# A change to a kernel

A Trainium2 kernel in raw Bass. Each change is traced through the code before it is run; then its result is given, and at the end why.

## The inputs

From the reference program:

~~~python
kernel_name = 'mk_sandwich_d2_jaxref_r8_f634f7'
~~~

The reference program's inputs, by name, type and shape:

~~~text
L0_attn_x: float32 [2, 512, 256]
L0_attn_rms_w: float32 [256]
L0_attn_wq: float32 [256, 256]
L0_attn_bq: float32 [256]
L0_attn_wk: float32 [256, 256]
L0_attn_bk: float32 [256]
L0_attn_wv: float32 [256, 256]
L0_attn_bv: float32 [256]
L0_attn_wo: float32 [256, 256]
L0_attn_bo: float32 [256]
L0_ffn_router_w: float32 [8, 256]
L0_ffn_down_w: float32 [8, 16, 256]
L0_ffn_up_w: float32 [8, 256, 16]
L1_attn_wq: float32 [256, 256]
L1_attn_wk: float32 [256, 256]
L1_attn_wv: float32 [256, 256]
L1_attn_wo: float32 [256, 256]
L1_attn_lq1: float32 [32]
L1_attn_lk1: float32 [32]
L1_attn_lq2: float32 [32]
L1_attn_lk2: float32 [32]
L1_ffn_router_w: float32 [256, 64]
L1_ffn_router_bias: float32 [64]
L1_ffn_wg: float32 [64, 256, 64]
L1_ffn_wu: float32 [64, 256, 64]
L1_ffn_wd: float32 [64, 64, 256]
L1_ffn_swg: float32 [2, 256, 256]
L1_ffn_swu: float32 [2, 256, 256]
L1_ffn_swd: float32 [2, 256, 256]
~~~

## The kernel

This version passes the check below. Parts that the changes do not touch are left out, as marked.

~~~python
from contextlib import ExitStack
import numpy as np
import concourse.bass as bass
from concourse import mybir
P = 128
B, S, D = 2, 512, 256
TOK = B * S
NT = TOK // P
TB = S // P
KT = D // P
HEADS0, HD0 = 16, 16
ROT = HD0 // 2
MAPS = 16
HEADS1, HD1 = 8, 32
HH = HD1 // 2
E0, I0 = 8, 16
E1, F1, TOPK1 = 64, 64, 4
SH, HS = 2, 256
EPS = 1e-5
RMS_EPS1 = 1.1920929e-07
LAMBDA_INIT = 0.2
NEG = -1.0e30
SLOT = (32, 64)
GROUPS = (4, 8)
CHUNKS = ((0,), (1, 3), (2,))
OFF = {0: 0, 1: 0, 3: S - P, 2: 0}
WIDTH = tuple(max(OFF[j] + S - P * j for j in tiles) for tiles in CHUNKS)
NCH = len(CHUNKS)
QSTEPS = 2 * NCH
QUADS = MAPS // 4
PSLOTS = 4
STEPS = QUADS * QSTEPS
WEIGH_AT = (5, 7, 8)
SUM_AT, TAKE_AT = 9, 10
LAST_STEP = STEPS - QSTEPS + TAKE_AT
NORMS = [(0, 0), (0, 1)] + [(k, b) for b in (0, 1) for k in (1, 2, 3, 4)] + \
        [(k, b) for b in (0, 1) for k in (5, 6)] + [(7, 0), (7, 1)]
TURNS = [(0, 0), (0, 1)] + [(k, b) for b in (0, 1) for k in (1, 2)] + [(3, 0), (3, 1)]
MAX_BANKS = 3
TURN_AT = ((9, 3), (17, 2), (25, 1), (26, 0))
MAX_STEPS = 27
def max_beside_ops():
    ops, narrow = [], 0
    for step in range(MAX_STEPS):
        free = 2 - 2 * (step % 2)
        if step < STEPS:
            tile, n = TB - 1 - step // 8, step % 8
            ops += [(step, "max", tile, 4 * (n // 2) + free + a) for a in range(2)]
            if step % 3 == 2:
                ops += [(step, "max", 0, 2 * narrow + a) for a in range(2)]
                narrow += 1
        ops += [(step, "turn", tile, None) for at, tile in TURN_AT if at == step]
    return ops
BESIDE = max_beside_ops()
LAST_HEAD = {tile: max(k for k, op in enumerate(BESIDE) if op[1:3] == ("max", tile)) for tile in range(TB)}
MAX_NO = [sum(op[1] == "max" for op in BESIDE[:k]) for k in range(len(BESIDE))]
TURN_NO = [sum(op[1] == "turn" for op in BESIDE[:k]) for k in range(len(BESIDE))]
# ... lines 58 to 62 left out
SHARED_AT = {OUT1 + TB: (0, 1), ROUTE + 1: (2,)}
SILU_AT = {NORM6: (0, 1), ROUTED_EXP: (2,)}
LATE = 6
LEFT = 4
NSB = SH * HS // P
PAIRS = E1 // 2
NTILE = -(-(TOK * TOPK1 + PAIRS * (P - 1)) // P // 8) * 8
U = 8
LAG_GU, LAG_TA, LAG_D = 1, 3, 5
NBODY = NTILE // U
MAGIC = 12582912.0
# ... lines 74 to 95 left out
def build(nc, x, rms_w, wqkv0, bqkv0, wo0, bo0, wrd0, up0, wqkv1, wo1, lvec, router1, rbias1, wgu1, wd1,
# ... lines 97 to 99 left out
    ALU, ACT, AX = mybir.AluOpType, mybir.ActivationFunctionType, mybir.AxisListType
    ctx = ExitStack()
    with ctx:
        def sb(name, shape, dt=f32):
            return ctx.enter_context(nc.sbuf_tensor(name, shape, dt))
        def at(name, offset, shape, dt):
            return nc.alloc_sbuf_tensor_at(name, shape, dt, offset=offset)
        def sem(name):
            return ctx.enter_context(nc.semaphore(name))
        X = sb("X", [P, NT, D])
        H = sb("H", [P, NT, D])
        XN = sb("XN", [P, NT, D])
        XT = sb("XT", [P, B, KT, S])
        QK = sb("QK", [P, 2, 2 * D])
        RA = sb("RA", [P, 2 * D])
        RB = sb("RB", [P, 2 * D])
# ... lines 116 to 120 left out
        base = nc.lookup_mloc(arena).addr
        QT = at("QT", base, [P, B, 8, S], f32r)
        KTr = at("KTr", base + 4 * 8192, [P, B, 8, S], f32r)
        PR = at("PR", base + 8 * 8192, [P, PSLOTS, 4, S], f32)
        RT = arena[:, 4 * 4096:4 * 4096 + D]
        MASKQ = XN[:, TB:TB + 2, :].rearrange("p t c -> p (t c)")
        MSK = [XN[:, 2 * r:2 * r + 2, :].rearrange("p t c -> p (t c)") for r in range(2)]
        WGU = arena[:, 0:E1 * KT * P]
        WD = arena[:, E1 * KT * P:E1 * KT * P + E1 // 2 * D]
        VA = sb("VA", [P, NT, HEADS0, 32])
        V1 = VA[:, :, :, :].rearrange("p t h c -> p t (h c)")[:, :, 0:D]
        OT = sb("OT", [P, 4, S])
        ones32 = sb("ones32", [P, 32])
        ident = sb("ident", [P, P])
        rope_sb = sb("rope_sb", [P, TB, 4, ROT])
        wq_sb = sb("wq_sb", [P, KT, 3 * D])
# ... lines 137 to 151 left out
        rr = sb("rr", [P, NT])
        mx = sb("mx", [P, NT, HEADS0])
        ss = sb("ss", [P, 2, 32])
        rs1 = sb("rs1", [P, 2, 32])
        den = sb("den", [P, 2, HEADS0])
        lgs = sb("lgs", [P, TB, E1])
        shl = sb("shl", [P, TB, E1])
# ... lines 159 to 166 left out
        NA, NB = KP0[:, 0, :], KP0[:, 1, :]
        q0 = QP0[:, :, :, :].rearrange("p b t c -> p (b t c)")
        XG = q0[:, 0:U * D].rearrange("p (r c) -> p r c", r=U)
        XGT = q0[:, U * D:U * D + 4 * D].rearrange("p (r c) -> p r c", r=4)
        Y = q0[:, U * D + 4 * D:U * D + 8 * D].rearrange("p (r c) -> p r c", r=4)
        kf = KP0[:, :, :].rearrange("p r c -> p (r c)")
        A = kf[:, 0:4 * P].rearrange("p (r c) -> p r c", r=4)
        AT = kf[:, 4 * P:8 * P].rearrange("p (r c) -> p r c", r=4)
        SG = RB[:, :].rearrange("p (r c) -> p r c", r=4)
        vf = VA[:, :, :, :].rearrange("p t h c -> p (t h c)")
        halfv = NT * TOPK1 * E1 // 2
        OHB = [vf[:, 2 * b * halfv:(2 * b + 1) * halfv].rearrange("p (t k e) -> p t k e", t=TB, k=TOPK1)
               for b in range(B)]
        PRDB = [vf[:, (2 * b + 1) * halfv:(2 * b + 2) * halfv].rearrange("p (t k e) -> p t k e", t=TB, k=TOPK1)
                for b in range(B)]
        NC = NT * TOPK1
        LO1 = [vf[:, (2 * b + 1) * halfv:(2 * b + 2) * halfv].bitcast(f16).rearrange("p (n c) -> p n c", n=NC // 2)
               for b in range(B)]
        HI1 = wq_sb[:, :, :].rearrange("p k c -> p (k c)").bitcast(f16).rearrange(
            "p (n c) -> p n c", n=NC)
        WSGU = q0[:, U * D:U * D + 8 * D].rearrange("p (n c) -> p n c", n=NSB)
        WSD = QK[:, :, :].rearrange("p a c -> p (a c)").rearrange("p (n c) -> p n c", n=NSB)
        SACT = [[OT[:, 2 * n + h, :] if n < 2 else
                 XN[:, 4 * h + 2 * (n - 2):4 * h + 2 * (n - 1), :].rearrange("p a c -> p (a c)") for h in range(B)]
                for n in range(NSB)]
        MKF = kf[:, 4 * P:8 * P].rearrange("p (t e) -> p t e", e=E1)
        MK = sb("MK", [P, NT, E1], bf16)
        before = sb("before", [P, P], bf16)
        onesb = sb("onesb", [P, P], bf16)
        ones64 = sb("ones64", [P, E1])
        iota16 = sb("iota16", [P, P], f16)
        iotaf = RA[:, P:2 * P]
        tokid = sb("tokid", [P, NT])
        tile_no = sb("tile_no", [P, 1])
        count2, slots2, upto, past, step2 = (bqkv_sb[:, PAIRS * a:PAIRS * (a + 1)] for a in range(5))
        slot0 = bqkv_sb[:, 5 * PAIRS:7 * PAIRS].rearrange("p (g a) -> p g a", a=2)
        slot8 = sb("slot8", [P, NT, 8])
        hi = sb("hi", [P, NC])
        lo = sb("lo", [P, NC])
        wk = sb("wk", [P, NC])
        wsum = sb("wsum", [P, 2 * NT])
# ... lines 208 to 215 left out
        TABG = sb("TABG", [1, NTILE + 2 * U], i32)
        TABW = sb("TABW", [1, NTILE + 2 * U], i32)
        PSUM = ctx.enter_context(nc.psum_tensor("PSUM", [P, 8, 512], f32))
        def bank(n, k=1):
            return PSUM[:, n:n + k, :].rearrange("p a c -> p (a c)")
        s_ld = sem("s_ld")
        s_x0 = sem("s_x0")
        s_x = sem("s_x")
        s_id = sem("s_id")
        s_wc = sem("s_wc")
        s_w0 = sem("s_w0")
        s_w1 = sem("s_w1")
        s_w1o = sem("s_w1o")
        s_dv = sem("s_dv")
        s_ac = sem("s_ac")
        s_fill = sem("s_fill")
        s_pool = sem("s_pool")
        s_const = sem("s_const")
        s_mask = sem("s_mask")
        s_mk = sem("s_mk")
        s_var = sem("s_var")
        s_rstd = sem("s_rstd")
        s_msq = sem("s_msq")
        s_rr = sem("s_rr")
        s_xn = sem("s_xn")
        s_xtps = sem("s_xtps")
        s_xt = sem("s_xt")
        s_qkv = sem("s_qkv")
        s_qkve = sem("s_qkve")
        s_ss = sem("s_ss")
        s_rs1 = sem("s_rs1")
        s_ro = sem("s_ro")
# ... lines 248 to 251 left out
        s_tev = sem("s_tev")
        s_mps = sem("s_mps")
        s_mrd = sem("s_mrd")
        s_neg = sem("s_neg")
        s_rqps = sem("s_rqps")
# ... lines 257 to 321 left out
        block = ctx.enter_context(nc.Block())
        def slot(l, m):
            if l == 0:
                return m // 4, 32 * (m % 4)
            head, part = m // 2, m % 2
            return 2 * (head // 2) + part, 64 * (head % 2)
        def tunits(l):
            return [(a, 4 * n) for a in (0, 1) for n in range(GROUPS[l] // 4)]
        MUNITS = [(i, n) for i in range(TB) for n in range(HEADS0)]
        def max_ops(step):
            return [(k, kind, tile, head) for k, (at, kind, tile, head) in enumerate(BESIDE) if at == step]
        def max_bank(k):
            return bank(5 + k % MAX_BANKS)
        def weigh_bank(b, q):
            return bank(4 + q % 2 if b else 4)
        def turn_bank(c, n):
            return bank(6 + n)
        def project_banks0(c):
            return (2, 3) if c == 1 else (4, 5)
        def norm_no(k, b):
            return NORMS.index((k, b)) + 1
        def turn_no(k, b):
            return TURNS.index((k, b)) + 1
        def map_of(l, n):
            q, c = n // 4, n % 4
            return n if l == 0 else 2 * (4 * (q // 2) + c) + q % 2
        def high_parts(sc, did, settle, qp, kp, rq, rk, d):
            did(sc.activation(qp[:, :, 0:d].bitcast(f32r), rq, ACT.Copy))
            did(sc.activation(kp[:, :, 0:d].bitcast(f32r), rk, ACT.Copy))
            did(sc.activation(qp[:, :, d:2 * d].bitcast(f32r), rq, ACT.Copy))
            did(sc.activation(kp[:, :, 2 * d:3 * d].bitcast(f32r), rk, ACT.Copy), s_hi)
        def high_parts1(sc, did, qp, kp, rq, rk, d):
            did(sc.activation(qp[:, :, 0:d].bitcast(f32r), rq, ACT.Copy))
            did(sc.activation(kp[:, :, 0:d].bitcast(f32r), rk, ACT.Copy), s_hi)
        def more_high_parts1(dv, did, qp, kp, rq, rk, d):
            did(dv.tensor_copy(qp[:, :, d:2 * d].bitcast(f32r), rq))
            did(dv.tensor_copy(kp[:, :, 2 * d:3 * d].bitcast(f32r), rk), s_hi2)
        def low_parts(pool, qp, kp, rq, rk, d):
            pool.tensor_tensor(qp[:, :, 2 * d:3 * d], rq, qp[:, :, 0:d], ALU.subtract)
            pool.tensor_tensor(kp[:, :, d:2 * d], rk, kp[:, :, 0:d], ALU.subtract).then_inc(s_pad, 1)
        def parts0(c):
            qp = QP0[:, c // TB, c % TB, :].rearrange("p (h c) -> p h c", c=32)
            kp = KP0[:, c % 2, :].rearrange("p (h c) -> p h c", c=32)
            ra = QK[:, 1, c % 2 * D:(c % 2 + 1) * D].rearrange("p (h f) -> p h f", f=ROT)
            return qp, kp, ra[:, 0:16, :], ra[:, 16:32, :], ROT
        def parts1(c):
            qp = QKP1[:, c % 2, 1, :].rearrange("p (h c) -> p h c", c=64)
            kp = QKP1[:, c % 2, 0, :].rearrange("p (h c) -> p h c", c=64)
            q16 = QK[:, c % 2, :].rearrange("p (m d) -> p m d", d=HH)
            return qp, kp, q16[:, 0:16, :], q16[:, 16:32, :], HH
        def at_step(step):
            q, r = divmod(step, QSTEPS)
            return q, r // 2, r % 2
        def weighs_at(step):
            for r, chunk in zip(WEIGH_AT, range(NCH)):
                q, rest = divmod(step - r, QSTEPS)
                if not rest and 0 <= q < QUADS:
                    return q, chunk
            return None
        def quad_at(step, at):
            q, rest = divmod(step - at, QSTEPS)
            return q if not rest and 0 <= q < QUADS else None
        def weighed(at, q):
            return NCH * (QUADS * at + q + 1)
        @block.sync
        def _(sp):
            sp.dma_start(X[:, 0:TB, :], x[0:S, :].rearrange("(t p) d -> p t d", p=P)).then_inc(s_x0, 16)
            sp.dma_start(ident[:, :], ident_in).then_inc(s_id, 16)
            sp.dma_start(X[:, TB:NT, :], x[S:TOK, :].rearrange("(t p) d -> p t d", p=P)).then_inc(s_x, 16)
            sp.dma_start(rms_sb[:, :], rms_w).then_inc(s_wc, 16)
            sp.dma_start(wq_sb[:, :, :], wqkv0.rearrange("(k p) n -> p k n", p=P)).then_inc(s_wc, 16)
            sp.dma_start(bqkv_sb[:, :], bqkv0.partition_broadcast(P)).then_inc(s_wc, 16)
            sp.dma_start(rope_sb[:, :, :, :], rope).then_inc(s_wc, 16)
            sp.dma_start(bo_sb[:, :], bo0.partition_broadcast(P)).then_inc(s_w0, 16)
            sp.dma_start(wo_sb[:, :, :], wo0.rearrange("(k p) n -> p k n", p=P)).then_inc(s_w0, 16)
            sp.dma_start(wrd_sb[:, :, :], wrd0.rearrange("(k p) n -> p k n", p=P)).then_inc(s_w0, 16)
            sp.dma_start(up_sb[:, :], up0).then_inc(s_w0, 16)
            sp.dma_start(RA[:, 0:P], before_in).then_inc(s_ld, 16)
            sp.dma_start(lv_sb[:, :, :].rearrange("p a c -> p (a c)"), lvec.partition_broadcast(P)).then_inc(s_ld, 16)
            sp.dma_start(r1_sb[:, :, :], router1.rearrange("(k p) n -> p k n", p=P)).then_inc(s_ld, 16)
            sp.dma_start(rb_sb[:, :], rbias1.partition_broadcast(P)).then_inc(s_ld, 16)
            sp.wait_ge(s_xtps, B)
            sp.dma_start(MASKQ, mask_in).then_inc(s_mask, 16)
            sp.wait_ge(s_qkv, NT)
            sp.dma_start(wq_sb[:, :, :], wqkv1.rearrange("(k p) n -> p k n", p=P)).then_inc(s_w1, 16)
            sp.wait_ge(s_wo, NT // 2)
            sp.dma_start(wo_sb[:, :, :], wo1.rearrange("(k p) n -> p k n", p=P)).then_inc(s_w1o, 16)
            sp.wait_ge(s_tps, 2 * NT + 4 * NT)
            sp.dma_start(WSGU, wsgu.rearrange("n p c -> p n c")).then_inc(s_ws, 16)
            sp.dma_start(WSD, wsd.rearrange("n p c -> p n c")).then_inc(s_ws, 16)
            sp.wait_ge(s_pv, weighed(3, QUADS - 1))
            for n in range(4):
                e = slice(8 * n, 8 * (n + 1))
                sp.dma_start(WGU[:, n * 4096:(n + 1) * 4096].rearrange("p (e c) -> p e c", e=8),
                             wgu1[e, :, :].rearrange("e p c -> p e c")).then_inc(s_wgu, 16)
            sp.wait_ge(s_xn, turn_no(3, 0))
            sp.dma_start(h_dram[0:S, :].rearrange("(t p) d -> p t d", p=P), XN[:, 0:TB, :]).then_inc(s_hd[0], 16)
            sp.wait_ge(s_xn, turn_no(3, 1))
            sp.dma_start(h_dram[S:TOK, :].rearrange("(t p) d -> p t d", p=P), XN[:, TB:NT, :]).then_inc(s_hd[1], 16)
            for n in range(2):
                sp.dma_start(WD[:, n * 4096:(n + 1) * 4096].rearrange("p (e c) -> p e c", e=16),
                             wd1[16 * n:16 * (n + 1), :, :].rearrange("e p c -> p e c")).then_inc(s_wd, 16)
            def store(i, m, row):
                sp.wait_ge(s_ye, i + 1)
                sp.dma_start(row, Y[:, m % 4, :]).then_inc(s_st[m % 4], 16)
            y_rows = y_dram.rearrange("(j m p) d -> j m p d", m=U, p=P)
            with sp.Fori(0, NBODY) as j:
                for m in range(U):
                    store(U * j + m, m, y_rows[bass.ds(j, 1), m].rearrange("a p d -> (a p) d"))
            sp.wait_ge(s_gup, NTILE)
            for r in range(4):
                sp.wait_ge(s_st[r], 16 * NTILE // 4)
            sp.dma_start(WSGU[:, LATE - NSB:NSB, :], wsgu[LATE - NSB:NSB].rearrange("n p c -> p n c")).then_inc(s_ws2, 16)
            sp.wait_ge(s_fin, 1)
            sp.dma_start(out[0:S, :].rearrange("(t p) d -> p t d", p=P), X[:, 0:TB, :]).then_inc(s_out, 16)
            for i in range(TB):
                sp.wait_ge(s_tfin, i + 1)
                sp.dma_start(out[S + i * P:S + (i + 1) * P, :], X[:, TB + i, :]).then_inc(s_out, 16)
            sp.wait_ge(s_out, 16 * (1 + TB))
        @block.gpsimd
        def _(pool):
            pool.memset(VA[:, :, :, :], 0.0).then_inc(s_fill, 1)
            pool.memset(KP0[:, :, :], 0.0).then_inc(s_fill, 1)
            pool.memset(QP0[:, :, :, :], 0.0)
            pool.wait_ge(s_fill, 2)
            pool.memset(VA[:, :, :, HD0:HD0 + 1], 1.0)
            pool.memset(KP0[:, :, :].rearrange("p r (h c) -> p r h c", c=32)[:, :, :, 3 * ROT:3 * ROT + 2], 1.0).then_inc(s_pool, 1)
            pool.iota(iota_f[:, :], [[1, E1]], base=0, channel_multiplier=0,
                      allow_small_or_imprecise_dtypes=True)
            pool.iota(iotaf[:, :], [[1, P]], base=1, channel_multiplier=0,
                      allow_small_or_imprecise_dtypes=True)
            pool.iota(tokid[:, :], [[P, NT]], base=-TOK, channel_multiplier=1,
                      allow_small_or_imprecise_dtypes=True)
            pool.iota(spread[:, :], [[1, 1]], base=-TOK, channel_multiplier=TOK // P,
                      allow_small_or_imprecise_dtypes=True)
            pool.iota(next_slot[:, :], [[1, 1]], base=1, channel_multiplier=P,
                      allow_small_or_imprecise_dtypes=True)
            pool.iota(tile_no[:, :], [[1, 1]], base=0, channel_multiplier=1,
                      allow_small_or_imprecise_dtypes=True).then_inc(s_pool, 1)
            for c in range(NT):
                pool.wait_ge(s_hi, c + 1)
                low_parts(pool, *parts0(c))
            def keep_past(l, b, step):
                at = 2 * l + b
                q, chunk, half = at_step(step)
                tiles = PR[:, (NCH * (QUADS * at + q) + chunk) % PSLOTS, 2 * half:2 * half + 2, :]
                pool.wait_ge(s_p, at * STEPS + step + 1)
                for j in CHUNKS[chunk]:
                    diag = tiles[:, :, OFF[j]:OFF[j] + P]
                    ins = pool.affine_select(diag, diag, [[0, 2], [1, P]], ALU.is_ge, 0.0, base=0, channel_multiplier=-1)
                ins.then_inc(s_mk, 1)
            def after0(b, step):
                i = step - PREP - 2
                if 0 <= i < TB:
                    c = b * TB + i
                    pool.wait_ge(s_hi, NT + c + 1)
                    low_parts(pool, *parts1(c))
            def attend(l, b, beside, steps):
                for step in range(max(STEPS, steps)):
                    if step < STEPS:
                        keep_past(l, b, step)
                    if step < steps:
                        beside(step)
# ... lines 485 to 488 left out
            def shared_gate(u):
                sact = SACT[u % NSB][u // NSB]
                pool.wait_ge(s_sg, u + 1)
                pool.tensor_tensor(sact, sact, (RA, RB)[u % 2][:, :], ALU.mult).then_inc(s_gt, 1)
# ... lines 493 to 513 left out
        def _(pe):
            def turn_tokens(k, b, first):
                pe.wait_ge(s_xn, turn_no(k, b))
                for kt in range(KT):
                    for i in range(TB):
                        mm = pe.transpose(bank(first + kt)[:, i * P:(i + 1) * P],
                                          XN[:, b * TB + i, kt * P:(kt + 1) * P], ident[:, :])
                mm.then_inc(s_xtps, 1)
            def project_qk(b, i, qk):
                for kt in range(KT):
                    pe.matmul(qk, XT[:, b, kt, i * P:(i + 1) * P], wq_sb[:, kt, 0:2 * D],
                              start=(kt == 0), stop=(kt == KT - 1))
            def project_v(b, i, v):
                for kt in range(KT):
                    mm = pe.matmul(v[:, 0:D], XT[:, b, kt, i * P:(i + 1) * P],
                                   wq_sb[:, kt, 2 * D:3 * D], start=(kt == 0), stop=(kt == KT - 1))
                mm.then_inc(s_qkv, 1)
            def turn_padded0(b, i, again):
                c = b * TB + i
                pe.wait_ge(s_pad, c + 1)
                for n, (q, g0) in enumerate(tunits(0)):
                    u = 2 * c + n
                    if u >= 2:
                        pe.wait_ge(s_tev, u - 1)
                    if again and n == 0:
                        pe.wait_ge(s_rq, again)
                    src = QP0[:, b, i, :] if q else KP0[:, c % 2, :]
                    for g in range(4):
                        mm = pe.transpose(turn_bank(c, n)[:, g * P:(g + 1) * P], src[:, g * P:(g + 1) * P], ident[:, :])
                    mm.then_inc(s_tps, 1)
            def maxima(b, i, n, o):
                g, row = slot(0, n)
                nk = (i + 1) * P
                pe.matmul(o[:, 0:nk], QT[row:row + 32, b, g, i * P:(i + 1) * P], KTr[row:row + 32, b, g, 0:nk],
                          start=True, stop=True).then_inc(s_mps, 1)
            def turn_again(b, i, o, no):
                pe.wait_ge(s_neg, b * TB + no + 1)
                for g in range(4):
                    mm = pe.transpose(o[:, g * P:(g + 1) * P], QP0[:, b, i, g * P:(g + 1) * P], ident[:, :])
                mm.then_inc(s_rqps, 1)
            def weigh(l, b, q, chunk):
                at = 2 * l + b
                c = QUADS * at + q
                pe.wait_ge(s_mk, at * STEPS + QSTEPS * q + 2 * (chunk + 1))
                if c and chunk == 0:
                    pe.wait_ge(s_pve, c if l or c <= QUADS else c - 1)
                for j in CHUNKS[chunk]:
                    for ones in range(1 + l):
# ... lines 562 to 573 left out
            def scores(l, b, step):
                c = (2 * l + b) * STEPS + step
                if c >= 2:
                    pe.wait_ge(s_p, c - 1)
                q, chunk, half = at_step(step)
                for j in CHUNKS[chunk]:
                    for k in (2 * half, 2 * half + 1):
                        g, row = slot(l, map_of(l, 4 * q + k))
                        mm = pe.matmul(bank(k)[:, OFF[j]:OFF[j] + S - j * P], KTr[row:row + SLOT[l], b, g, j * P:(j + 1) * P],
                                       QT[row:row + SLOT[l], b, g, j * P:S], start=True, stop=True)
                mm.then_inc(s_sc, 1)
            def attend(l, b, beside, steps):
                for step in range(max(LAST_STEP + 1, steps)):
                    if step < STEPS:
                        scores(l, b, step)
                    if beside is max_beside and step < steps:
                        beside(step)
                    if weighs_at(step):
                        weigh(l, b, *weighs_at(step))
                    if beside is not max_beside and step < steps:
                        beside(step)
            def max_beside(step):
                for k, kind, tile, head in max_ops(step):
                    if k >= MAX_BANKS:
                        if BESIDE[k - MAX_BANKS][1] == "max":
                            pe.wait_ge(s_mrd, len(MUNITS) + MAX_NO[k - MAX_BANKS] + 1)
                        else:
                            pe.wait_ge(s_rq, TB + TURN_NO[k - MAX_BANKS] + 1)
                    if kind == "max":
                        maxima(1, tile, head, max_bank(k))
                    else:
                        turn_again(1, tile, max_bank(k), TURN_NO[k])
# ... lines 606 to 703 left out
            def after1(b, step):
                if b:
                    for u in SHARED_AT.get(step, ()):
                        shared_up(u)
                for i in range(TB):
# ... lines 709 to 721 left out
                if step == ROUTE:
# ... lines 723 to 727 left out
                    mm.then_inc(s_rt, 1)
            pe.wait_ge(s_id, 16)
            for b in range(B):
                turn_tokens(0, b, 2 * b)
            pe.wait_ge(s_wc, 64)
            turned, again = 0, 0
            for kind, n in opening():
# ... lines 735 to 739 left out
                    project_qk(n // TB, n % TB, bank(project_banks0(n)[0]))
                if kind == "v":
                    project_v(n // TB, n % TB, bank(project_banks0(n)[1]))
                if kind == "turn":
                    turn_padded0(n // TB, n % TB, again)
                    turned = n
                if kind == "again":
                    pe.wait_ge(s_tev, 2 * turned + 1)
                    turn_again(0, n, bank(6), n)
                    again = n + 1
                if kind == "pair":
                    if n == 0:
                        pe.wait_ge(s_mask, 16)
                    if n == 1:
                        pe.wait_ge(s_qkve, 2)
                    if n % (HEADS0 // 2) == 0:
                        pe.wait_ge(s_tev, 2 * (n // (HEADS0 // 2)) + 2)
                    if n >= 2:
                        pe.wait_ge(s_mrd, 2 * (n - 1))
                    for m in (2 * n, 2 * n + 1):
                        maxima(0, *MUNITS[m], bank(m % 4))
            pe.wait_ge(s_tev, 2 * NT)
            pe.wait_ge(s_qkve, NT)
            pe.wait_ge(s_const, 2)
            pe.wait_ge(s_w0, 64)
            pe.wait_ge(s_ld, 64)
            pe.wait_ge(s_rq, TB)
            pe.wait_ge(s_mrd, len(MUNITS))
            attend(0, 0, max_beside, MAX_STEPS)
            pe.wait_ge(s_rq, 2 * TB)
            attend(0, 1, lambda step: after0(0, step), AFTER0)
            pe.wait_ge(s_tev, 2 * NT + 2 * TB)
            pe.wait_ge(s_tevk, 2 * TB)
# ... lines 773 to 781 left out
            for c in range(NT):
                o = bank(4)[:, c * E1:(c + 1) * E1]
                pe.matmul(o, before[:, :], MK[:, c, :], start=True, stop=(c == 0))
                for c2 in range(c):
                    pe.matmul(o, onesb[:, :], MK[:, c2, :], start=False, stop=(c2 == c - 1))
            for c in range(NT):
                mm = pe.matmul(bank(7)[:, 0:E1], onesb[:, :], MK[:, c, :], start=(c == 0), stop=(c == NT - 1))
            mm.then_inc(s_rank, 1)
            shared_up(3)
            for n in range(NC):
                if n == 9:
                    pe.wait_ge(s_ediag, 1)
                    pe.matmul(bank(7)[:, P:2 * P], onesb[:, :], ediag[:, :], start=True, stop=True).then_inc(s_eps, 1)
                pe.wait_ge(s_lo1, n + 1)
                mm = pe.matmul(bank(5)[:, 0:NTILE], LO1[n // (NC // 2)][:, n % (NC // 2), :], HI1[:, n, 0:NTILE],
# ... lines 797 to 800 left out
            def columns(tab, top, i):
                _, v = nc.values_load_multi_w_load_instructions(
                    tab[0:1, i:i + 4], engines=[mybir.EngineType.PE], min_val=0, max_val=top,
                    skip_runtime_bounds_check_because="the pair is at most 31")
                return v
            ups, downs = {}, {}
            def fetch_up(i):
                if i < NTILE + LAG_GU:
                    ups[i // 4] = columns(TABG, (PAIRS - 1) * KT * 2 * P, i)
            def fetch_down(i):
                if i < NTILE + LAG_D:
                    downs[i // 4] = columns(TABW, (PAIRS - 1) * D, i)
            def step(i):
                if i < NTILE:
# ... lines 815 to 817 left out
                    for kt in range(KT):
                        mm = pe.transpose(bank(i % 2)[:, kt * P:(kt + 1) * P], XG[:, i % U, kt * P:(kt + 1) * P], ident[:, :])
                    mm.then_inc(s_tx, 1)
                if i % 4 == 1:
                    fetch_down(i + 3)
                if 0 <= i - LAG_D:
# ... lines 824 to 827 left out
                    pe.matmul(bank(6 + r % 2)[:, 0:D], AT[:, r, :], WD[:, bass.ds(downs[i // 4][i % 4], D)],
                              start=True, stop=True).then_inc(s_d, 1)
                if i % 4 == 2:
                    fetch_up(i + 2)
# ... lines 832 to 840 left out
                if 0 <= i - LAG_TA < NTILE:
                    t, r = i - LAG_TA, (i - LAG_TA) % 4
                    pe.wait_ge(s_a, t + 1)
                    if t >= 2:
                        pe.wait_ge(s_ate, t - 1)
                    pe.transpose(bank(4 + r % 2)[:, 0:P], A[:, r, :], ident[:, :]).then_inc(s_ta, 1)
            pe.wait_ge(s_wgu, 64)
            pe.wait_ge(s_wd, 32)
# ... lines 849 to 853 left out
            def shared_down(c):
                for n in range(NSB):
                    mm = pe.matmul(bank(4 + c // 2)[:, c % 2 * D:(c % 2 + 1) * D],
                                   SACT[n][c // TB][:, c % TB * P:(c % TB + 1) * P], WSD[:, n, :],
                                   start=(n == 0), stop=(n == NSB - 1))
                if c % 2:
                    mm.then_inc(s_sd, 1)
# ... lines 861 to 870 left out
        def _(sc):
            last = [None, 0]
            counts = {}
            def did(ins, s=None):
                s = s or s_ac
                ins.then_inc(s, 1)
                counts[id(s)] = counts.get(id(s), 0) + 1
                last[:] = [s, counts[id(s)]]
            def settle():
                sc.wait_ge(last[0], last[1])
            def root(src, dst, bias, s):
                did(sc.activation(dst, src, ACT.Ln, bias=bias, scale=1.0))
                settle()
                did(sc.activation(dst, dst, ACT.Exp, scale=-0.5), s)
            def rstd_of(k, b):
                sc.wait_ge(s_var, norm_no(k, b))
                t = slice(b * TB, (b + 1) * TB)
                root(mv[:, t, 1], rstd[:, t], eps_sb[:, 0:1], s_rstd)
            def store_xt(k, b, first):
                sc.wait_ge(s_xtps, turn_no(k, b))
                for kt in range(KT):
                    ins = sc.activation(XT[:, b, kt, :], bank(first + kt), ACT.Copy,
                                        scale=rms_sb[:, kt:kt + 1] if k == 0 else 1.0)
                    did(ins, s_xt if kt == KT - 1 else None)
            def store_padded(b, i, u, q, g0, o):
                sc.wait_ge(s_tps, u + 1)
                dst = (QT if q else KTr)[:, b, g0:g0 + 4, i * P:(i + 1) * P]
                did(sc.activation(dst, o.rearrange("p (g c) -> p g c", g=4), ACT.Copy), s_tev)
            def store_again(b, i, o, no):
                sc.wait_ge(s_rqps, b * TB + no + 1)
                did(sc.activation(QT[:, b, 0:4, i * P:(i + 1) * P], o.rearrange("p (g c) -> p g c", g=4), ACT.Copy), s_rq)
# ... lines 902 to 917 left out
            def sums(l, b, q):
                if l:
                    n = b * 4 + q
                    sc.wait_ge(s_pv, weighed(2 + b, q))
                    if n:
                        sc.wait_ge(s_pve, 8 + n)
                    did(sc.activation(NA, bank(5), ACT.Ln))
                    settle()
                    did(sc.activation(NA, NA, ACT.Exp, scale=-1.0), s_na)
            def max_beside(step):
                for k, kind, tile, head in max_ops(step):
                    if kind == "turn":
                        store_again(1, tile, max_bank(k), TURN_NO[k])
# ... lines 931 to 977 left out
            def shared_silu(u):
                sc.wait_ge(s_gu, u + 1)
                if 2 <= u < LEFT + 2:
                    sc.wait_ge(s_gt, u - 1)
                if u >= LEFT + 2:
                    sc.wait_ge(s_gt2, u - 1 - LEFT)
                if u % NSB == 2:
                    sc.wait_ge(s_hd[u // NSB], 16)
                did(sc.activation((RA, RB)[u % 2][:, :], bank(2 * (u % 2)), ACT.Silu))
                did(sc.activation(SACT[u % NSB][u // NSB], bank(2 * (u % 2) + 1), ACT.Copy), s_sg)
# ... lines 988 to 1035 left out
            def step(i, m):
                fixed = isinstance(i, int)
                def wait(s, value):
                    if not fixed or value > 0:
                        sc.wait_ge(s, value)
                if not fixed or i < NTILE:
                    sc.wait_ge(s_tx, i + 1)
                    wait(s_gup, i - 3)
                    sc.activation(XGT[:, m % 4, :], bank(m % 2)[:, 0:D], ACT.Copy).then_inc(s_xe, 1)
                if not fixed or i >= 1:
                    r = (m - 1) % 4
                    sc.wait_ge(s_gup, i)
# ... lines 1048 to 1056 left out
            step(NTILE, 0)
            sc.wait_ge(s_a, NTILE)
            for u in range(LATE, 2 * NSB):
                shared_silu(u)
            rstd_of(7, 0)
            for i in range(TB):
                sc.wait_ge(s_tvar, i + 1)
                root(mv[:, TB + i, 1:2], rstd[:, TB + i:TB + i + 1], eps_sb[:, 0:1], s_trstd)
        @block.vector
        def _(dv):
            last = [None, 0]
            counts = {}
            def did(ins, s=None):
                s = s or s_dv
                ins.then_inc(s, 1)
                counts[id(s)] = counts.get(id(s), 0) + 1
                last[:] = [s, counts[id(s)]]
            def settle():
                dv.wait_ge(last[0], last[1])
            def stats(k, b, src):
                for i in range(TB):
                    did(dv.bn_stats(st[:, b * TB + i, :], src[:, b * TB + i, :]))
                settle()
                for i in range(TB):
                    t = b * TB + i
                    did(dv.bn_aggr(mv[:, t, :], st[:, t, :]), s_var if i == TB - 1 else None)
            def normalise(k, b, src, dst, s=None):
                dv.wait_ge(s_rstd, norm_no(k, b))
                for i in range(TB):
                    t = b * TB + i
                    did(dv.tensor_scalar(dst[:, t, :], src[:, t, :], mv[:, t, 0:1], rstd[:, t:t + 1],
                                         ALU.subtract, ALU.mult), s if i == TB - 1 else None)
            def add_norm(k, b):
                normalise(k, b, H, H)
                settle()
                t = slice(b * TB, (b + 1) * TB)
                did(dv.tensor_tensor(X[:, t, :], X[:, t, :], H[:, t, :], ALU.add))
                settle()
            def bc(ap, n):
                return ap.unsqueeze(1).broadcast_to([P, n, ap.shape[-1]])
# ... lines 1097 to 1123 left out
            def prepare0(b, i):
                c = b * TB + i
                if c == 2:
                    dv.wait_ge(s_ld, 64)
                    did(dv.tensor_copy(before[:, :], RA[:, 0:P]), s_const)
                dv.wait_ge(s_qkv, c + 1)
                settle()
                did(dv.tensor_tensor(VA[:, c, :, 0:HD0], bank(project_banks0(c)[1])[:, 0:D].rearrange("p (h c) -> p h c", c=HD0),
                                     bqkv_sb[:, 2 * D:3 * D].rearrange("p (h c) -> p h c", c=HD0), ALU.add))
                did(dv.tensor_tensor(QK[:, 0, :], bank(project_banks0(c)[0]), bqkv_sb[:, 0:2 * D], ALU.add), s_qkve)
                settle()
                if c >= 2:
                    dv.wait_ge(s_pad, c - 1)
                pairs = QK[:, 0, :].rearrange("p (h f t) -> p h f t", f=ROT, t=2)
                ra = QK[:, 1, c % 2 * D:(c % 2 + 1) * D].rearrange("p (h f) -> p h f", f=ROT)
                rb = RT[:, :].rearrange("p (h f) -> p h f", f=ROT)
                did(dv.tensor_tensor(ra, pairs[:, :, :, 0], bc(rope_sb[:, i, 0, :], 32), ALU.mult))
                did(dv.tensor_tensor(rb, pairs[:, :, :, 1], bc(rope_sb[:, i, 1, :], 32), ALU.mult))
                settle()
                did(dv.tensor_tensor(ra, ra, rb, ALU.add), s_ro)
            def maxima(b, m, i, n, o, last_head):
                nk, c = (i + 1) * P, b * TB + i
                dv.wait_ge(s_mps, b * len(MUNITS) + m + 1)
                if b or m >= 2:
                    dv.wait_ge(s_mrd, b * len(MUNITS) + m - 1)
                did(dv.tensor_tensor_reduce(MSK[m % 2][:, 0:nk], o[:, 0:nk], MASKQ[:, S - nk:S], op0=ALU.add, op1=ALU.max,
                                            scale=1.0, scalar=NEG, accum_out=mx[:, c, n:n + 1]), s_mrd)
                if last_head:
                    qp = QP0[:, b, i, :].rearrange("p (n c) -> p n c", c=32)
                    settle()
                    did(dv.tensor_scalar(qp[:, :, 3 * ROT].bitcast(f32r), mx[:, c, :], -1.0, None, ALU.mult))
                    settle()
                    did(dv.scalar_tensor_tensor(out=qp[:, :, 3 * ROT + 1], in0=mx[:, c, :], scalar=-1.0,
                                                in1=qp[:, :, 3 * ROT], op0=ALU.mult, op1=ALU.subtract), s_neg)
            def choose(b, E, k, lg, bias):
                src = lgs[:, :, 0:E]
                did(dv.tensor_reduce(red[:, 0:TB], lg, AX.X, ALU.max))
                if bias is not None:
                    did(dv.tensor_tensor(src, lg, bias, ALU.add))
                else:
                    did(dv.tensor_copy(src, lg))
                settle()
                did(dv.tensor_tensor(shl[:, :, 0:E], lg, red[:, 0:TB].unsqueeze(2).broadcast_to([P, TB, E]), ALU.subtract))
                for i in range(TB):
                    did(dv.max(top[:, i, :], lgs[:, i, 0:E]))
                settle()
                for i in range(TB):
                    did(dv.max_index(idx[:, i, :], top[:, i, :], lgs[:, i, 0:E]))
                settle()
                did(dv.tensor_copy(idxf[:, :, 0:TOPK1], idx[:, :, 0:TOPK1]))
                for n in range(k):
                    settle()
                    did(dv.tensor_tensor((oh if n == 0 else oh2)[:, :, 0:E], bc(iota_f[:, 0:E], TB),
                                         idxf[:, :, n].unsqueeze(2).broadcast_to([P, TB, E]), ALU.is_equal))
                    if n:
                        settle()
                        did(dv.tensor_tensor(oh[:, :, 0:E], oh[:, :, 0:E], oh2[:, :, 0:E], ALU.add))
# ... lines 1181 to 1198 left out
            def attend(l, b, beside, steps):
                for step in range(max(LAST_STEP + 1, steps)):
                    take_at = TAKE_AT if l or b else SUM_AT
                    if quad_at(step, take_at) is not None:
                        evacuate(l, b, quad_at(step, take_at))
                    if step < steps:
                        beside(step)
            def max_beside(step):
                for k, kind, tile, head in max_ops(step):
                    if kind == "max":
                        maxima(1, MAX_NO[k], tile, head, max_bank(k), k == LAST_HEAD[tile])
            def after0(b, step):
                for r in range(TB // 2):
# ... lines 1212 to 1274 left out
                for i in range(TB):
# ... lines 1276 to 1278 left out
                    if step == at:
# ... lines 1280 to 1282 left out
                        settle()
                        did(dv.tensor_reduce(ss[:, c % 2, :], RA[:, :].rearrange("p (m d) -> p m d", d=HH), AX.X, ALU.add), s_ss)
                    if step == at + 1:
                        dv.wait_ge(s_rs1, c + 1)
# ... lines 1287 to 1292 left out
                if 0 <= i < TB:
                    c = b * TB + i
                    for n in (0, 1):
                        q, g0 = tunits(1)[n]
                        dv.wait_ge(s_tps, 2 * NT + 4 * c + n + 1)
                        did(dv.tensor_copy(KTr[:, b, g0:g0 + 4, i * P:(i + 1) * P],
                                           bank(n).rearrange("p (g c) -> p g c", g=4)), s_tevk)
            def weights(b):
                did(dv.tensor_tensor(PRDB[b], OHB[b], exl[:, :, :].unsqueeze(2).broadcast_to([P, TB, TOPK1, E1]), ALU.mult))
                settle()
                did(dv.tensor_reduce(wk[:, b * TB * TOPK1:(b + 1) * TB * TOPK1].rearrange("p (t k) -> p t k", k=TOPK1),
                                     PRDB[b], AX.X, ALU.add))
            def after1(b, step):
                if step == LN5:
# ... lines 1307 to 1314 left out
                if step == ROUTE:
# ... lines 1316 to 1322 left out
                    for i in range(TB):
                        did(dv.max(top[:, i, :], idxf[:, i, :]), s_rte if i == TB - 1 else None)
                    settle()
                    did(dv.tensor_tensor(OHB[b], iota_f[:, :].unsqueeze(1).unsqueeze(1).broadcast_to([P, TB, TOPK1, E1]),
                                         top[:, :, 0:TOPK1].unsqueeze(3).broadcast_to([P, TB, TOPK1, E1]), ALU.is_equal))
                    settle()
                    did(dv.tensor_tensor(PRDB[b][:, :, 0:2, :], OHB[b][:, :, 0:2, :], OHB[b][:, :, 2:4, :], ALU.add))
                    settle()
                    with nc.allow_low_precision(reason="zeros and ones"):
                        did(dv.tensor_tensor(MK[:, t, :], PRDB[b][:, :, 0, :], PRDB[b][:, :, 1, :], ALU.add), s_oh)
                if step == ROUTED_EXP:
                    dv.wait_ge(s_rex, b + 1)
                    settle()
                    weights(b)
            for kind, n in opening():
                if kind == "parts":
                    prepare0(n // TB, n % TB)
                if kind == "pair":
                    if n == 0:
                        dv.wait_ge(s_mask, 16)
                    for m in (2 * n, 2 * n + 1):
                        maxima(0, m, *MUNITS[m], bank(m % 4), MUNITS[m][1] == HEADS0 - 1)
            dv.wait_ge(s_w0, 64)
            for h in range(B):
                t = slice(h * TB, (h + 1) * TB)
                did(dv.tensor_tensor(H[:, t, :], H[:, t, :], bc(bo_sb[:, :], TB), ALU.add))
            did(dv.tensor_tensor(lv_sb[:, 0:4:2, :], lv_sb[:, 0:4:2, :], lv_sb[:, 1:4:2, :], ALU.mult))
            settle()
            did(dv.tensor_reduce(lam_sb[:, 0:2], lv_sb[:, 0:4:2, :], AX.X, ALU.add), s_lamd)
            did(dv.tensor_copy(iota16[:, :], iotaf[:, :]))
            dv.wait_ge(s_lame, 1)
            did(dv.tensor_tensor(lam_sb[:, 0:1], lam_sb[:, 3:4], lam_sb[:, 2:3], ALU.subtract))
            settle()
            did(dv.tensor_scalar(lam_sb[:, 1:2], lam_sb[:, 0:1], -LAMBDA_INIT, None, ALU.add))
# ... lines 1357 to 1387 left out
            for c in range(NT):
                did(dv.max(slot8[:, c, :], MKF[:, c, :]))
            settle()
            n4 = hi[:, :].rearrange("p (t k) -> p t k", k=TOPK1)
# ... lines 1392 to 1442 left out
            def shared_gate(u):
                sact = SACT[u % NSB][u // NSB]
                dv.wait_ge(s_sg, u + 1)
                did(dv.tensor_tensor(sact, sact, (RA, RB)[u % 2][:, :], ALU.mult), s_gt2)
# ... lines 1447 to 1454 left out
            def step(i, m):
                fixed = isinstance(i, int)
                def has(lag):
                    return not fixed or 0 <= i - lag < NTILE
                def wait(s, value):
                    if not fixed or value > 0:
                        dv.wait_ge(s, value)
# ... lines 1462 to 1474 left out
                if has(LAG_GU):
# ... lines 1476 to 1478 left out
                    for half in range(2):
                        par = odd[:, half, t:t + 1] if fixed else odd[:, half, bass.ds(t, 1)]
                        ins = dv.scalar_tensor_tensor(out=A[:, r, half * F1:(half + 1) * F1], in0=SG[:, r, half * F1:(half + 1) * F1], scalar=par,
                                                      in1=bank(2 + r % 2)[:, (2 + half) * F1:(3 + half) * F1], op0=ALU.mult, op1=ALU.mult)
                    ins.then_inc(s_a, 1)
            for m in range(U):
                step(m, m)
# ... lines 1486 to 1490 left out
            def finish(c):
                dv.wait_ge(s_trstd, c - TB + 1)
                did(dv.tensor_scalar(H[:, c, :], H[:, c, :], mv[:, c, 0:1], rstd[:, c:c + 1], ALU.subtract, ALU.mult))
                settle()
                did(dv.tensor_tensor(X[:, c, :], X[:, c, :], H[:, c, :], ALU.add), s_tfin)
# ... lines 1496 to 1521 left out
_ORDER = ["x", "rms_w", "wqkv0", "bqkv0", "wo0", "bo0", "wrd0", "up0", "wqkv1", "wo1", "lvec", "router1", "rbias1",
# ... lines 1523 to 1539 left out
    def slots(w):
        return w.reshape(D, HEADS1 // 2, 2, 2, HH).transpose(0, 1, 3, 2, 4).reshape(D, D)
    def experts(w):
        return w.reshape(PAIRS, 2, KT, P, F1).transpose(0, 3, 2, 1, 4)
    def shared(w):
        return w.reshape(SH, KT, P, HS // P, P).transpose(0, 3, 2, 1, 4).reshape(NSB, P, KT * P)
# ... lines 1546 to 1562 left out
def kernel(**inputs):
    import concourse.bacc as bacc
    from concourse.bass_utils import run_bass_kernel_spmd
    arrays = {**layouts({k: np.asarray(v) for k, v in inputs.items()}), **constants()}
    nc = bacc.Bacc("TRN2", target_bir_lowering=False, num_devices=1)
    aps = [nc.dram_tensor(f"in_{n}", arrays[n].shape, mybir.dt.float32, kind="ExternalInput").ap() for n in _ORDER]
    out = nc.dram_tensor("out_x", (TOK, D), mybir.dt.float32, kind="ExternalOutput").ap()
    h_dram = nc.dram_tensor("tokens", (TOK, D), mybir.dt.float32).ap()
    y_dram = nc.dram_tensor("expert_outputs", (NTILE * P, D), mybir.dt.float32).ap()
    build(nc, *aps, out, h_dram, y_dram)
    r = run_bass_kernel_spmd(nc, [{f"in_{n}": arrays[n] for n in _ORDER}], core_ids=[0])
    return r.results[0]["out_x"].reshape(B, S, D)
~~~

## The check

Each version is built for the chip and then run in the instruction-level simulator with its race detector on. The run must end, and the outputs must be finite and agree with the reference within bounds. A version can fail by a data race, a semaphore race, a deadlock, NaN or inf, wrong values, a read of memory that it has not written, or a refusal by the build. The simulator fills memory that was never written with NaN and refuses most reads of bytes that still belong to an earlier tile.

## Change 1, to the kernel above

~~~diff
--- before.py
+++ after.py
@@ -192,6 +192,8 @@
         MKF = kf[:, 4 * P:8 * P].rearrange("p (t e) -> p t e", e=E1)
         MK = sb("MK", [P, NT, E1], bf16)
         before = sb("before", [P, P], bf16)
+        identb = sb("identb", [P, P], bf16)
+        maskb = sb("maskb", [P, P], bf16)
         onesb = sb("onesb", [P, P], bf16)
         ones64 = sb("ones64", [P, E1])
         iota16 = sb("iota16", [P, P], f16)
@@ -232,6 +234,7 @@
         s_pool = sem("s_pool")
         s_const = sem("s_const")
         s_mask = sem("s_mask")
+        s_maskb = sem("s_maskb")
         s_mk = sem("s_mk")
         s_var = sem("s_var")
         s_rstd = sem("s_rstd")
@@ -458,6 +461,11 @@
                       allow_small_or_imprecise_dtypes=True)
             pool.iota(tile_no[:, :], [[1, 1]], base=0, channel_multiplier=1,
                       allow_small_or_imprecise_dtypes=True).then_inc(s_pool, 1)
+            pool.memset(maskb[:, :], 0.0).then_inc(s_fill, 1)
+            pool.wait_ge(s_fill, 3)
+            pool.affine_select(maskb[:, :], maskb[:, :], [[-1, P]], ALU.is_ge, NEG, base=0, channel_multiplier=1).then_inc(s_maskb, 1)
+            pool.wait_ge(s_id, 16)
+            pool.tensor_copy(identb[:, :], ident[:, :]).then_inc(s_maskb, 1)
             for c in range(NT):
                 pool.wait_ge(s_hi, c + 1)
                 low_parts(pool, *parts0(c))
@@ -546,6 +554,15 @@
                 nk = (i + 1) * P
                 pe.matmul(o[:, 0:nk], QT[row:row + 32, b, g, i * P:(i + 1) * P], KTr[row:row + 32, b, g, 0:nk],
                           start=True, stop=True).then_inc(s_mps, 1)
+            def maxima_pair(n):
+                i, head = MUNITS[2 * n]
+                for a in range(2):
+                    g, row = slot(0, head + a)
+                    pe.matmul(bank((2 * n + a) % 4)[:, 0:(i + 1) * P], QT[row:row + 32, 0, g, i * P:(i + 1) * P],
+                              KTr[row:row + 32, 0, g, 0:(i + 1) * P], start=True, stop=False)
+                for a in range(2):
+                    mm = pe.matmul(bank((2 * n + a) % 4)[:, i * P:(i + 1) * P], identb[:, :], maskb[:, :], start=False, stop=True)
+                mm.then_inc(s_mps, 2)
             def turn_again(b, i, o, no):
                 pe.wait_ge(s_neg, b * TB + no + 1)
                 for g in range(4):
@@ -749,15 +766,14 @@
                     again = n + 1
                 if kind == "pair":
                     if n == 0:
-                        pe.wait_ge(s_mask, 16)
+                        pe.wait_ge(s_maskb, 2)
                     if n == 1:
                         pe.wait_ge(s_qkve, 2)
                     if n % (HEADS0 // 2) == 0:
                         pe.wait_ge(s_tev, 2 * (n // (HEADS0 // 2)) + 2)
                     if n >= 2:
                         pe.wait_ge(s_mrd, 2 * (n - 1))
-                    for m in (2 * n, 2 * n + 1):
-                        maxima(0, *MUNITS[m], bank(m % 4))
+                    maxima_pair(n)
             pe.wait_ge(s_tev, 2 * NT)
             pe.wait_ge(s_qkve, NT)
             pe.wait_ge(s_const, 2)
@@ -1144,17 +1160,28 @@
             def maxima(b, m, i, n, o, last_head):
                 nk, c = (i + 1) * P, b * TB + i
                 dv.wait_ge(s_mps, b * len(MUNITS) + m + 1)
-                if b or m >= 2:
-                    dv.wait_ge(s_mrd, b * len(MUNITS) + m - 1)
+                if m == 0:
+                    dv.wait_ge(s_mask, 16)
+                dv.wait_ge(s_mrd, b * len(MUNITS) + m - 1)
                 did(dv.tensor_tensor_reduce(MSK[m % 2][:, 0:nk], o[:, 0:nk], MASKQ[:, S - nk:S], op0=ALU.add, op1=ALU.max,
                                             scale=1.0, scalar=NEG, accum_out=mx[:, c, n:n + 1]), s_mrd)
                 if last_head:
+                    negate(b, i)
+            def negate(b, i):
+                    c = b * TB + i
                     qp = QP0[:, b, i, :].rearrange("p (n c) -> p n c", c=32)
                     settle()
                     did(dv.tensor_scalar(qp[:, :, 3 * ROT].bitcast(f32r), mx[:, c, :], -1.0, None, ALU.mult))
                     settle()
                     did(dv.scalar_tensor_tensor(out=qp[:, :, 3 * ROT + 1], in0=mx[:, c, :], scalar=-1.0,
                                                 in1=qp[:, :, 3 * ROT], op0=ALU.mult, op1=ALU.subtract), s_neg)
+            def maxima_pair(n):
+                i, head = MUNITS[2 * n]
+                dv.wait_ge(s_mps, 2 * n + 2)
+                dv.tensor_reduce(mx[:, i, head:head + 2], PSUM[:, 2 * n % 4:2 * n % 4 + 2, 0:(i + 1) * P], AX.X, ALU.max).then_inc(s_mrd, 2)
+                if head == HEADS0 - 2:
+                    dv.wait_ge(s_mrd, 2 * n + 2)
+                    negate(0, i)
             def choose(b, E, k, lg, bias):
                 src = lgs[:, :, 0:E]
                 did(dv.tensor_reduce(red[:, 0:TB], lg, AX.X, ALU.max))
@@ -1338,10 +1365,7 @@
                 if kind == "parts":
                     prepare0(n // TB, n % TB)
                 if kind == "pair":
-                    if n == 0:
-                        dv.wait_ge(s_mask, 16)
-                    for m in (2 * n, 2 * n + 1):
-                        maxima(0, m, *MUNITS[m], bank(m % 4), MUNITS[m][1] == HEADS0 - 1)
+                    maxima_pair(n)
             dv.wait_ge(s_w0, 64)
             for h in range(B):
                 t = slice(h * TB, (h + 1) * TB)
~~~

### Trace

1. Inventory.
 - Hunk 1 adds SBUF `identb` and `maskb`, both [128,128] bf16, 256 bytes per partition each.
 - Hunk 2 adds `s_maskb`.
 - Hunk 3 adds Pool work: memset of `maskb` (+1 `s_fill`), a wait for 3, `affine_select` (+1 `s_maskb`), a wait on `s_id`, and a copy of `ident` to `identb` (+1 `s_maskb`).
 - Hunk 4 adds PE `maxima_pair`: banks 0..3, `s_mps` +2.
 - Hunk 5 makes PE wait for `s_maskb` 2 instead of `s_mask` 16 and calls the pair form.
 - Hunk 6 alters DVE `maxima` (waits), splits out `negate`, and adds DVE `maxima_pair`: reads two banks, writes `mx`, `s_mrd` +2 by a bare `then_inc`.
 - Hunk 7 makes the DVE opening loop call the pair form and drops its `s_mask` wait.

2. Space and Pool. Growth is 512 bytes; the total cannot be formed. The memset lifts `s_fill` from 2 to 3, and `pool.wait_ge(s_fill, 3)` puts the select after it. The select keeps 0 where `p - col >= 0` and writes NEG where the key column exceeds the query partition. The copy follows `s_id` 16, so `ident` has landed. PE waits for `s_maskb` 2, which needs both increments, so both operands are written before the first read.

3. Mask value. The product is sum over p of `identb[p,q] * maskb[p,k]`, hence `maskb[q,k]`. NEG is finite in bf16, so zero times NEG gives no NaN. Allowed columns get plus zero; forbidden ones go to about -1e30. The extra matmul covers columns `i*P:(i+1)*P`, the diagonal block for tile i. Earlier key tiles need no mask. Values agree with the old MASKQ addition.

4. PSUM accumulation. For n=0, i=0: bank 0 gets start=True on columns 0:128, bank 1 likewise, then start=False on 0:128 of each. For n=8, i=1, head 0: start=True on 0:256, then start=False on 128:256. For n=31, i=3: banks 2 and 3, start=True on 0:512, then 384:512. The Trainium skill's PSUM page says a flagless matmul adds where the bits are set; the preceding start=True set them in the same bank, and the two groups are in different banks. The accumulation is sound.

5. Does one `then_inc(s_mps, 2)` cover both banks? It sits on the last of four matmuls, and the Trainium skill's TensorE page says MATMULs complete in program order. DVE waits for `2n+2`: 2 at n=0, 64 at n=31. Covered.

6. Bank reuse. Pair n and pair n-2 share banks. PE waits for `s_mrd >= 2(n-1)`; for n=2 this is 2, reached by DVE pair 0. For n=31 it is 60, reached by pair 29. The two-bank reduction reads `(2n)%4` and the next bank, output `[P,2]`, matching `mx[:, i, head:head+2]`. Banks 2 and 3 at n=1 still wait for `s_qkve` 2. Closed.

7. The removed mask waits. The opening no longer touches MASKQ or MSK. At the first beside maximum, b=1 and m=0, so `dv.wait_ge(s_mask, 16)` runs before XN is read or written. The DMA itself waited for `s_xtps` 2, so the transposes have read XN. The next wait is `s_mrd >= 63`; the value steps from 62 to 64 and meets it. No deadlock.

8. `negate(0, i)`. At head 14, n=7, DVE waits for `s_mrd >= 16` before calling it. The reduce result is complete, and the `settle()` inside waits on an older increment, harmlessly. The middle and last tiles use 32, 48 and 64. The opening's row maxima are ordered.

9. `negate(1, i)` is reached differently. Who orders it after its reduction? In `maxima` the reduction is `did(dv.tensor_tensor_reduce(...), s_mrd)`, then `negate(b, i)` starts with `settle()`. That waits for `last[0], last[1]`, where `last[1]` is `counts[id(s)]`, a Python tally raised only inside `did`. Previously 64 `did` calls on `s_mrd` had been tallied by the end of the opening. Now the opening increments with `.then_inc(s_mrd, 2)` outside `did`, so the tally is still 0 when the real semaphore is 64.

10. Numbers for the first beside tile. Tile 3 takes steps 0 to 7, two heads per step, 16 in all; narrow maxima of tile 0 join at steps 2 and 5, four more. Its last head is therefore the twentieth maximum, `MAX_NO` 19. Its completion takes `s_mrd` to 84. `settle()` waits for `s_mrd >= 20`, already true since the opening. The wait before the reduction, `64 + 19 - 1 = 82`, covers only maxima up to number 17. Nothing waits for 83 or 84.

11. The next instruction is `tensor_scalar(qp..., mx[:, c, :], -1.0, ...)` reading all 16 heads, including the ones just issued. The Trainium skill's VectorE page states that DRAIN does not make a same-engine read after write safe, and no wait on the reduction stands here. So the accumulator write to `mx` and this read are unordered. The later settle within `negate` uses `s_dv` and comes after the first read. The same shortfall of 64 repeats for tiles 2, 1 and 0; the last count is at most 64. Parts of `evacuate` and `after0` are left out and cannot mend it, since no line stands between the reduction and `negate`.

12. Weighing. Mask arithmetic, PSUM banks and the opening waits hold. The certain fault on every schedule is the stale tally behind `settle()` in the batch-1 beside maxima: `mx` is read while the last `tensor_tensor_reduce` may be in flight. It should be reported as a data race on `mx`, ahead of any value difference. A builder dislike of an increment of 2 is possible but unsupported by a printed line.

Verdict before the run: it fails with a data race (chance of passing: 5 in 100).

### Result

The version failed with a data race.

~~~text
RaceCondition: Single-core race (core 0)
READ(mx) without proper synchronization with prior op WRITE(mx) which is DVE instruction #170, but this READ is only synchronized with DVE instructions through #169.
Prior Instruction I-6129 : DVE TENSOR_TENSOR_REDUCE_ADD_MAX wait:S[s_mrd]>=81 out=[dt.float32@XN_set:[[2048, 128], [1, 512]], dt.float32@mx_set+124:[[128, 128], [1, 1]]] in=[dt.float32@PSUM_set+2560:[[4096, 128], [1, 512]], dt.float32@XN_set+1024:[[2048, 128], [1, 512]], -1000000000000000000000000000000, 1] isa_opcode=174 verify=True op_name=TENSOR_TENSOR_REDUCE_ADD_MAX rd1_en=True subdim=0 shape=CustomDveShape.TTSS imm2=0.0 row=1 perf_max=0 stateful=False 
Current Instruction I-6134 : DVE TensorScalarPtr wait:S[s_mrd]>=20 out=[dt.float32r@QP0_set+3608:[[4096, 128], [32, 16]]] in=[dt.float32@mx_set+112:[[128, 128], [1, 16]], -1] op0=AluOpType.mult reverse0=False op1=AluOpType.bypass reverse1=False apply_transpose=False is_tensor_scalar_addr=False is_scalar_tensor_tensor=False is_tensor_tensor_scan=False negate_second_output=False  update:S[s_dv]++1
~~~

## Trying a fix

Steps 9 to 11 found this: I-6134 reads `mx` after `s_mrd>=20`, 64 short of 84. I-6129 waits for 81, so it is maximum 18, head 12 at `mx_set+124`, also uncovered. The bare `then_inc(s_mrd, 2)` must enter `counts` and `last`.

~~~diff
--- before.py
+++ after.py
@@ -1180,4 +1180,6 @@
                 dv.wait_ge(s_mps, 2 * n + 2)
                 dv.tensor_reduce(mx[:, i, head:head + 2], PSUM[:, 2 * n % 4:2 * n % 4 + 2, 0:(i + 1) * P], AX.X, ALU.max).then_inc(s_mrd, 2)
+                counts[id(s_mrd)] = 2 * n + 2
+                last[:] = [s_mrd, 2 * n + 2]
                 if head == HEADS0 - 2:
                     dv.wait_ge(s_mrd, 2 * n + 2)
~~~

The opening now tallies 64, so the twentieth beside maximum tallies 84 and `settle()` in `negate` waits for it. Later tiles gain the same 64. A `settle()` after an opening pair again waits on `s_mrd`, an increment already issued by the same engine, so no deadlock follows. Space and instruction increments stay the same. The remaining risk is a later race or a value difference that this race hid, perhaps in lines left out. Chance of passing: 88 in 100.

The patched version passed the check.

The run confirms that tallying the opening's 64 increments cures the race under the check; it was not run on a chip. The added lines put back the tally and the `settle()` target that the earlier kernel had, and give up no part of the change. The kept wait for `2 * n + 2` now repeats the `settle()` in `negate(0, i)`. No other printed DVE line raises `s_mrd` outside `did`.

## Why change 1 failed

The deciding rule is in the Trainium skill's VectorE page: the DRAIN after every DVE op does not make a same-engine read after write safe; here no wait on the reduction and no explicit drain stood between the two. Before the change the 64 opening maxima went through `did`, so the same `settle()` waited for 84.

On a chip, head 13, written by the instruction just before the read, is likely read stale (not run); an op lies between head 12's write and the read.

The trace in hindsight. The forecast was right, for the right cause. Step 9 decided it, and step 10 recounts correctly to maximum 19, a wait for 20 and an end value of 84.

Step 10 is false in "Nothing waits for 83 or 84": on DVE, maxima 20 and 21 wait for 64 + 20 - 1 = 83 and 64 + 21 - 1 = 84. Both come after the read, so the finding stands.

Step 3's "Values agree with the old MASKQ addition" rested on the contents of `mask_in`, which are not printed. The patched version's pass shows that the outputs stay within bounds, not that each row maximum is the same. It also settles the step 12 doubt about an increment of 2.

To carry over. When a change moves an increment out of a helper that tallies a semaphore, compare the helper's tally with the semaphore's real value at every later wait built from it, also in code the change merely splits off.
